# A change to a kernel

A Trainium2 kernel in Tile for eight cores. Each change is traced through the code before it is run; then its result is given, and at the end why.

## The reference

~~~python
import numpy as np
import jax
import jax.numpy as jnp
def _softmax(x, axis=-1):
    return jax.nn.softmax(x, axis=axis)
def _gelu(x):
    return jax.nn.gelu(x, approximate=True)
def _silu(x):
    return jax.nn.silu(x)
def _sigmoid(x):
    return jax.nn.sigmoid(x)
def _layernorm(x, axis=-1, eps=1e-05):
    m = jnp.mean(x, axis=axis, keepdims=True)
    v = jnp.var(x, axis=axis, keepdims=True)
    return (x - m) / jnp.sqrt(v + eps)
def _scatter_add(tgt, idx, src, axis=0):
    return tgt.at[idx].add(src)
def _segment_sum(src, seg, n):
    return jax.ops.segment_sum(src, seg, n)
kernel_name = 'mk_adj_ffn_d1_adj_r2_0ff995'
def setup_float32(seed: int=0):
    np.random.seed(seed)
    _w = jnp.asarray
    def _rec_inputs():
        import jax
        import jax.numpy as jnp
        _gk = jax.random.key(0)
        x = -0.0002928 + 1 * jax.random.normal(jax.random.fold_in(_gk, 1), (4096, 128), jnp.float32)
        _w = (1.0 + jnp.arange(4096, dtype=jnp.float32)) ** (-0.5)
        _w = _w / _w.mean()
        _pij = jnp.clip(0.00390625 * _w[:, None] * _w[None, :], 0.0, 1.0)
        _a = jax.random.uniform(jax.random.fold_in(_gk, 2), (4096, 4096)) < _pij
        _a = jnp.logical_or(_a, jnp.eye(4096, dtype=bool))
        _af = _a.astype(jnp.float32)
        _af = _af * jax.random.uniform(jax.random.fold_in(_gk, 3), (4096, 4096), jnp.float32, 0.05, 6.10351e-05)
        adj = _af
        return (x, adj)
    x, adj = _rec_inputs()
    def _L0_gnn_setup():
        import jax, jax.numpy as jnp
        import numpy as np
        N_NODES = 8192
        D_FEAT = 128
        key = jax.random.key(0)
        k1, k2, k3 = jax.random.split(key, 3)
        x = jax.random.normal(k1, (N_NODES, D_FEAT), dtype=jnp.float32)
        adj_matrix = jax.random.uniform(k2, (N_NODES, N_NODES), dtype=jnp.float32) / N_NODES
        W = jax.random.normal(k3, (D_FEAT, D_FEAT), dtype=jnp.float32) / np.sqrt(D_FEAT)
        b = jnp.zeros((D_FEAT,), dtype=jnp.float32)
        return {'x': x, 'adj_matrix': adj_matrix, 'W': W, 'b': b}
    _L0_gnn_all = _L0_gnn_setup()
    _L0_gnn_in = {k: v for k, v in _L0_gnn_all.items() if k in ('W', 'b')}
    del _L0_gnn_all
    def _L0_ffn_setup():
        import jax, jax.numpy as jnp
        import numpy as np
        D_IN, D_HID, D_OUT = (128, 256, 128)
        N_EXPERTS, TOP_K = (64, 2)
        B, S = (8, 2048)
        key = jax.random.key(0)
        ks = jax.random.split(key, 8)
        scale_in = 1.0 / np.sqrt(D_IN)
        scale_hid = 1.0 / np.sqrt(D_HID)
        return {'x': jax.random.normal(ks[0], (B, S, D_IN), dtype=jnp.float32), 'Wr': jax.random.uniform(ks[1], (D_IN, N_EXPERTS), jnp.float32, -scale_in, scale_in), 'br': jax.random.uniform(ks[2], (N_EXPERTS,), jnp.float32, -scale_in, scale_in), 'W1': jax.random.uniform(ks[3], (N_EXPERTS, D_IN, D_HID), jnp.float32, -scale_in, scale_in), 'b1': jax.random.uniform(ks[4], (N_EXPERTS, D_HID), jnp.float32, -scale_in, scale_in), 'W2': jax.random.uniform(ks[5], (N_EXPERTS, D_HID, D_OUT), jnp.float32, -scale_hid, scale_hid), 'b2': jax.random.uniform(ks[6], (N_EXPERTS, D_OUT), jnp.float32, -scale_hid, scale_hid)}
    _L0_ffn_all = _L0_ffn_setup()
    _L0_ffn_in = {k: v for k, v in _L0_ffn_all.items() if k in ('Wr', 'br', 'W1', 'b1', 'W2', 'b2')}
    del _L0_ffn_all
    return {'x': x, 'adj': adj, 'L0_gnn_W': _L0_gnn_in['W'], 'L0_gnn_b': _L0_gnn_in['b'], 'L0_ffn_Wr': _L0_ffn_in['Wr'], 'L0_ffn_br': _L0_ffn_in['br'], 'L0_ffn_W1': _L0_ffn_in['W1'], 'L0_ffn_b1': _L0_ffn_in['b1'], 'L0_ffn_W2': _L0_ffn_in['W2'], 'L0_ffn_b2': _L0_ffn_in['b2']}
def reference_float32(x, adj, L0_gnn_W, L0_gnn_b, L0_ffn_Wr, L0_ffn_br, L0_ffn_W1, L0_ffn_b1, L0_ffn_W2, L0_ffn_b2):
    import jax
    import jax.numpy as jnp
    def _L0_gnn_ref(x, adj_matrix, W, b):
        import jax, jax.numpy as jnp
        import numpy as np
        N_NODES = 8192
        D_FEAT = 128
        h = jnp.einsum('nd,ed->ne', x, W) + b
        return jnp.matmul(adj_matrix, h)
    def _L0_ffn_ref(x, Wr, br, W1, b1, W2, b2):
        import jax, jax.numpy as jnp
        import numpy as np
        D_IN, D_HID, D_OUT = (128, 256, 128)
        N_EXPERTS, TOP_K = (64, 2)
        B, S = (8, 2048)
        Bx, Sx, D = x.shape
        xf = x.reshape(-1, D)
        T = xf.shape[0]
        E = Wr.shape[1]
        logits = xf @ Wr + br
        topk_logits, topk_idx = jax.lax.top_k(logits, TOP_K)
        gates = jax.nn.softmax(topk_logits, axis=1)
        combine = jnp.zeros((T, E), xf.dtype).at[jnp.arange(T)[:, None], topk_idx].add(gates)
        out = jnp.zeros((T, W2.shape[-1]), xf.dtype)
        for e in range(E):
            h = jax.nn.relu(xf @ W1[e] + b1[e])
            y = h @ W2[e] + b2[e]
            out = out + combine[:, e:e + 1] * y
        return out.reshape(Bx, Sx, -1)
    x = x + _L0_gnn_ref(_layernorm(x, axis=-1), adj, L0_gnn_W, L0_gnn_b)
    x = x + _L0_ffn_ref(_layernorm(x, axis=-1)[None], L0_ffn_Wr, L0_ffn_br, L0_ffn_W1, L0_ffn_b1, L0_ffn_W2, L0_ffn_b2)[0]
    return x
_drawn_inputs = setup_float32
def setup_float32(seed=0):
    import zlib
    import numpy as np
    out = dict(_drawn_inputs(seed))
    spreads = {'L0_gnn_b': (0.0, 0.1)}
    factors = {'L0_ffn_b1': 3.983}
    for name, (base, spread) in spreads.items():
        noise = np.random.default_rng([zlib.crc32(name.encode()), seed]).standard_normal(out[name].shape)
        drawn = base * np.exp(spread * noise) if base else spread * noise
        out[name] = jnp.asarray(drawn.astype(out[name].dtype))
    for name, factor in factors.items():
        out[name] = (out[name] * factor).astype(out[name].dtype)
    return out
def setup_inputs():
    return {k: jnp.asarray(v).astype(jnp.bfloat16) for k, v in setup_float32(0).items()}
def reference(**inputs):
    out = reference_float32(**{k: v.astype(jnp.float32) for k, v in inputs.items()})
    return jax.tree.map(lambda v: v.astype(jnp.bfloat16), out)
~~~

## The kernel

This version passes the check below. Parts that the changes do not touch are left out, as marked.

~~~python
from contextlib import ExitStack
import numpy as np
from concourse import mybir
import concourse.bass as bass
from concourse.libnrt import CoreAddress, get_dma_mask_from_physical, logical_to_physical_core_id
C = 32
NOV = 4
BF = mybir.dt.bfloat16
F32 = mybir.dt.float32
I32 = mybir.dt.int32
U32 = mybir.dt.uint32
Alu = mybir.AluOpType
Act = mybir.ActivationFunctionType
AX = mybir.AxisListType
PE = mybir.EngineType.PE
ACT = mybir.EngineType.Activation
DVE = mybir.EngineType.DVE
POOL = mybir.EngineType.Pool
EPS = 1e-5
PAD, TAKEN = -3.0e38, 3.0e38
XCH = [(0, 4), (4, 4), (8, 8), (16, 8), (24, 8)]
LN_POOL = [6, 9, 11, 14, 17, 20, 25]
LN_DVE = [22, 23, 26, 27, 28, 29, 30, 31]
CHA = [(0, 20), (20, 12)]
CHB = [(0, 16), (16, 10), (26, 6)]
def dma_mask(arm, a, b):
    return get_dma_mask_from_physical(*(logical_to_physical_core_id(c, arm.node_id_4) for c in (a, b)))
def input_shard_spec():
    return {}
def kernel(tc, ins, outs):
# ... lines 31 to 35 left out
    with ExitStack() as es:
        cst = es.enter_context(tc.sbuf_pool(name="cst", bufs=1))
        accp = es.enter_context(tc.psum_pool(name="accp", bufs=1))
        ptp = es.enter_context(tc.psum_pool(name="ptp", bufs=2))
        def sb(name, shape, dt=F32):
            return cst.tile(shape, dt, name=name)
        Wn = sb("Wn", [128, 128], BF)
        nc.scalar.dma_start(out=Wn[:], in_=ins["L0_gnn_W"])
        WT = sb("WT", [128, 128], BF)
# ... lines 45 to 51 left out
        for k, (lo, n) in enumerate(XCH):
# ... lines 53 to 57 left out
        for h, ch in enumerate((CHA, CHB)):
            for k, (lo, n) in enumerate(ch):
                t = sb(f"at{h}{k}", [128, n, 256], BF)
                nc.sync.dma_start_transpose(out=t[:], in_=mine[h, :, lo * 128:(lo + n) * 128])
                at[h].extend(t[:, j, :] for j in range(n))
        xo = sb("xo", [128, 4, 128], BF)
        xm = x.rearrange("(s p c h) d -> c p h s d", s=2, p=128, c=8, h=2)[bass.ds(pid, 1)]
        for h in range(2):
            nc.gpsimd.dma_start(out=xo[:, 2 * h:2 * h + 2, :], in_=xm[:, :, h].rearrange("o p s d -> (o p) s d"))
        b1 = sb("b1", [128, 256], BF)
        nc.gpsimd.memset(b1[64:128, :], 0.0)
        nc.gpsimd.dma_start(out=b1[0:64, :], in_=ins["L0_ffn_b1"])
        b2 = sb("b2", [64, 128], BF)
        nc.gpsimd.dma_start(out=b2[:], in_=ins["L0_ffn_b2"])
        w1 = sb("w1", [128, 64, 256], BF)
        w2 = sb("w2", [128, 64, 256], BF)
        def load_w1(k):
            e = slice(k * 8, (k + 1) * 8)
            nc.sync.dma_start(out=w1[:, e, :], in_=ins["L0_ffn_W1"][e].rearrange("e p f -> p e f"))
        def load_w2(k, queue=nc.sync):
            e = slice(k * 8, (k + 1) * 8)
            queue.dma_start(out=w2[:, e, :],
                            in_=ins["L0_ffn_W2"][e].rearrange("e (p s) f -> p e (s f)", s=2))
        for k in range(0, 8, 2):
# ... lines 82 to 87 left out
        epsc = sb("epsc", [128, 1])
        nc.gpsimd.memset(epsc[:], EPS)
        lns = []
        for k in range(4):
            t = sb(f"ln{k}", [128, 8, 128], BF)
            nc.gpsimd.memset(t[:, :, 127:128], 1.0)
            lns.append(t)
        onesf = sb("onesf", [128, 128])
        nc.gpsimd.memset(onesf[:], 1.0)
        ones = sb("ones", [128, 128], BF)
        nc.gpsimd.tensor_copy(ones[:], onesf[:])
        ident = sb("ident", [128, 128], BF)
        nc.gpsimd.affine_select(ident[:], onesf[:], pattern=[[1, 128]], compare_op=Alu.is_equal,
                                fill=0.0, base=0, channel_multiplier=-1)
        tri = sb("tri", [128, 128], BF)
        nc.gpsimd.affine_select(tri[:], onesf[:], pattern=[[1, 128]], compare_op=Alu.is_gt,
                                fill=0.0, base=0, channel_multiplier=-1)
        io_i = sb("io_i", [128, 64], I32)
        nc.gpsimd.iota(io_i[:], pattern=[[1, 64]], base=0, channel_multiplier=0)
        iota64 = sb("iota64", [128, 64], BF)
        nc.gpsimd.tensor_copy(iota64[:], io_i[:])
        io_c = sb("io_c", [128, 1], I32)
        nc.gpsimd.iota(io_c[:], pattern=[[0, 1]], base=0, channel_multiplier=1)
        iocol = sb("iocol", [64, 1], BF)
        nc.gpsimd.tensor_copy(iocol[:], io_c[0:64])
        ic_i = sb("ic_i", [128, 4, C, 4], I32)
        nc.gpsimd.iota(ic_i[:], pattern=[[0, 4], [1, C], [0, 4]], base=1, channel_multiplier=0)
        iotac = sb("iotac", [128, 4, C, 4], BF)
        nc.gpsimd.tensor_copy(iotac[:], ic_i[:])
        iv_i = sb("iv_i", [128, C, NOV], I32)
        nc.gpsimd.iota(iv_i[:], pattern=[[1, C], [C, NOV]], base=1, channel_multiplier=0)
        iotav = sb("iotav", [128, C * NOV], BF)
        nc.gpsimd.tensor_copy(iotav[:], iv_i[:].rearrange("p c e -> p (c e)"))
        em_i = sb("em_i", [128, 2, 4], I32)
        nc.gpsimd.iota(em_i[:, 0, :], pattern=[[0, 4]], base=0, channel_multiplier=1)
        nc.gpsimd.iota(em_i[:, 1, :], pattern=[[1, 4]], base=0, channel_multiplier=0)
        emm = sb("emm", [128, 4], I32)
        nc.vector.tensor_single_scalar(emm[:], em_i[:, 0, :], 3, Alu.bitwise_and)
        emask = sb("emask", [128, 4])
        nc.vector.tensor_tensor(emask[:], emm[:], em_i[:, 1, :], Alu.is_equal)
        nc.gpsimd.memzero(every[:])
        acc = accp.tile([128, 4, 128], F32, name="acc")
        misc = accp.tile([128, 512], F32, name="misc")
        gs_ps = misc[:, 0:64].rearrange("p (g t e) -> p g t e", g=4, t=4)
        gso_ps = misc[:, 64:64 + NOV]
        cnt_ps = misc[0:64, 72:200]
        base_ps = misc[:, 200:264]
        nbr_ps = misc[:, 264:328]
        bcol_ps = misc[0:64, 328:328 + NOV]
        eb_ps = misc[0:1, 336:336 + NOV]
        rt_ps = misc[:, 344:472]
        gv_ps = misc[:, 472:472 + 4 * NOV].rearrange("p (q b) -> p q b", q=4)
        xg = accp.tile([128, 4, C, 4], F32, name="xg")
        xnh = sb("xnh", [128, 4, 128], BF)
        M = sb("M", [128, 4, 64], BF)
        G = sb("G", [128, 4, 64], BF)
        posf = sb("posf", [128, 4, 64])
        posb = sb("posb", [128, 4, 64], BF)
        P = sb("P", [128, 4, 4, 4, C, 4], BF)
        Pov = sb("Pov", [128, 2, 4, C * NOV], BF)
        gv = sb("gv", [128, 4, NOV], BF)
        PT = sb("PT", [128, 17, 4, 128], BF)
        mx = sb("mx", [128, 4, 8])
        rstd = sb("rstd2", [128, 4])
        lg = sb("lg", [128, 4, 70])
        nc.gpsimd.memset(lg[:, :, 64:70], PAD)
        lgr = sb("lgr", [128, 4, 70])
        ebase = sb("ebase", [128, 4])
        nc.gpsimd.memset(ebase[:], float(np.e))
        def build_P(g, qs):
            for q in qs:
                nc.vector.tensor_tensor(
                    P[:, g, q],
                    posb[:, q, g * 16:(g + 1) * 16].rearrange("p (t e) -> p t e", t=4).unsqueeze(2)
                    .broadcast_to([128, 4, C, 4]), iotac[:], Alu.is_equal)
        def gather(g, qs):
            for q in qs:
                nc.tensor.matmul(xg[:], xnh[:, q, :], P[:, g, q], start=(q == 0), stop=(q == 3),
                                 skip_group_check=True)
        def transposes(g, h):
            pt = ptp.tile([128, 4, 2, 128], BF, name="pt", tag="pt")
            for t in range(4):
                for r in range(2):
                    nc.tensor.transpose(pt[:, t, r, :], P[:, g, 2 * h + r, t].rearrange("p c e -> p (c e)"), ident[:])
            return g, h, pt
        def keep(g, h, pt, parts=(0, 2)):
            d = PT[:, g * 4:g * 4 + 4, 2 * h:2 * h + 2, :]
            for t in parts:
                nc.scalar.copy(d[:, t:t + 2], pt[:, t:t + 2])
        e2 = sb("e2", [128, 4])
        gg = []
        def gates_1():
            dl = sb("dl", [128, 4])
            nc.vector.tensor_tensor(dl[:], mx[:, :, 1], mx[:, :, 0], Alu.subtract)
            nc.vector.tensor_tensor(dl[:], dl[:], rstd[:], Alu.mult)
            nc.gpsimd.tensor_tensor(e2[:], ebase[:], dl[:], Alu.pow)
        def gates_2():
            den = sb("den", [128, 4])
            nc.vector.tensor_scalar(den[:], e2[:], 1.0, None, Alu.add)
            g1 = sb("g1", [128, 4])
            nc.vector.reciprocal(g1[:], den[:])
            g2 = sb("g2", [128, 4])
            nc.vector.tensor_tensor(g2[:], e2[:], g1[:], Alu.mult)
            gd = sb("gd", [128, 4])
            nc.vector.tensor_tensor(gd[:], g1[:], g2[:], Alu.subtract)
            return g2, gd
        def gates_3():
            g2, gd = gg[0]
            top = sb("top", [128, 4, 64])
            for q in range(4):
                nc.vector.tensor_scalar(top[:, q, :], lg[:, q, 0:64], mx[:, q, 0:1], gd[:, q:q + 1],
                                        Alu.is_equal, Alu.mult)
            for q in range(4):
                nc.vector.scalar_tensor_tensor(G[:, q, :], top[:, q, :], g2[:, q:q + 1], M[:, q, :],
                                               Alu.add, Alu.mult)
        nm_i = sb("nm_i", [1, 1], I32)
        eb_i = sb("eb_i", [1, NOV], I32)
        wov = sb("wov", [128, 2, NOV, 256], BF)
        ind = sb("ind", [128, NOV], BF)
        nc.gpsimd.memset(ind[64:128, :], 0.0)
        nb = sb("nb", [64, 128], BF)
        fit = sb("fit", [128, 1])
        ovt = sb("ovt", [128, 4, 64])
        ss = sb("ss", [128, 2, 4])
        def count():
            for q in range(4):
                nc.tensor.matmul(cnt_ps, M[:, q, :], ones[:], start=(q == 0), stop=(q == 3))
        def plan_blocks():
            nb_i = sb("nb_i", [64, 128], I32)
            nc.vector.tensor_scalar(nb_i[:], cnt_ps, -1.0, 0.0, Alu.add, Alu.max)
            nc.vector.tensor_single_scalar(nb_i[:], nb_i[:], 5, Alu.logical_shift_right)
            nc.vector.tensor_copy(nb[:], nb_i[:])
        def plan_bases():
            nc.tensor.matmul(base_ps, nb[:], tri[0:64, 0:64], start=True, stop=True)
            nc.tensor.matmul(nbr_ps, nb[:], ident[0:64, 0:64], start=True, stop=True)
            nc.tensor.matmul(bcol_ps, tri[0:64, 0:64], nb[:, 0:NOV], start=True, stop=True)
        def plan_owners():
            bcol = sb("bcol", [64, 2, NOV])
            nc.vector.tensor_copy(bcol[:, 0, :], bcol_ps)
            nc.vector.tensor_tensor(bcol[:, 1, :], bcol_ps, nb[:, 0:NOV], Alu.add)
            ge = sb("ge", [64, 2, NOV])
            nc.vector.tensor_tensor(ge[:], bcol[:], iota64[0:64, 0:NOV].unsqueeze(1).broadcast_to([64, 2, NOV]),
                                    Alu.is_le)
            nc.vector.tensor_tensor(ind[0:64], ge[:, 0, :], ge[:, 1, :], Alu.subtract)
        def load_owners():
            nc.tensor.matmul(eb_ps, iocol[:], ind[0:64], start=True, stop=True)
            nc.vector.tensor_copy(eb_i[:], eb_ps)
            _, ebs = nc.values_load_multi_w_load_instructions(eb_i[:], engines=[POOL], min_val=0, max_val=63)
            for k, w in enumerate(("L0_ffn_W1", "L0_ffn_W2")):
                for b in range(NOV):
                    nc.gpsimd.dma_start(out=wov[:, k, b, :],
                                        in_=ins[w][bass.ds(ebs[b], 1)].rearrange("o (p s) f -> p (o s f)", s=k + 1))
        def slots_1():
            nbr = sb("nbr", [128, 64])
            nc.vector.tensor_copy(nbr[:], nbr_ps)
            tot = sb("tot", [128, 1])
            nc.vector.tensor_reduce(tot[:], nbr[:], AX.X, Alu.add)
            mxn = sb("mxn", [128, 1])
            nc.vector.tensor_reduce(mxn[:], nbr[:], AX.X, Alu.max)
            big = sb("big", [128, 1])
            nc.vector.tensor_single_scalar(big[:], tot[:], NOV + 0.5, Alu.is_gt)
            nc.vector.tensor_tensor(nm_i[:], mxn[0:1], big[0:1], Alu.mult)
            nc.vector.tensor_scalar(fit[:], big[:], -1.0, 1.0, Alu.mult, Alu.add)
            b32 = sb("b32", [128, 64])
            nc.vector.tensor_scalar(b32[:], base_ps, float(C), float(-C), Alu.mult, Alu.add)
            nc.vector.tensor_tensor(ovt[:], posf[:], b32[:].unsqueeze(1).broadcast_to([128, 4, 64]), Alu.add)
            nc.vector.scalar_tensor_tensor(ovt[:], posf[:], C + 0.5, ovt[:], Alu.is_gt, Alu.mult)
        def slots_2():
            nc.vector.tensor_reduce(ss[:, 0, :], ovt[:], AX.X, Alu.max)
            nc.vector.tensor_reduce(ss[:, 1, :], ovt[:], AX.X, Alu.add)
            nc.vector.tensor_tensor(ss[:, 1, :], ss[:, 1, :], ss[:, 0, :], Alu.subtract)
            nc.vector.tensor_scalar(ss[:], ss[:], fit[:], None, Alu.mult)
        Po = sb("Po", [128, 4, C * NOV], BF)
        def slots_3(k, engine):
            for q in range(4):
                engine.tensor_scalar(Pov[:, k, q], iotav[:], ss[:, k, q:q + 1], None, Alu.is_equal)
        with tc.psum_pool(name="gp", bufs=1) as gp:
            YT = gp.tile([128, 4, 128], F32, name="YT")
            ZT = gp.tile([128, 512], F32, name="ZT")
            LP = gp.tile([128, 2, 4, 64], F32, name="LP")
# ... lines 268 to 294 left out
            def drain(keep):
                while len(actq) > keep:
                    dst, src, sc, bi = actq.pop(0)
                    nc.scalar.activation(dst, src, Act.Identity, bias=bi, scale=sc)
# ... lines 299 to 327 left out
            wt_ps = ptp.tile([128, 128], BF, name="wt_ps", tag="pt")
# ... lines 329 to 337 left out
            with tc.manual_schedule(engines={PE}):
                for q in range(4):
                    nc.tensor.matmul(YT[:, q, :], xo[:, q, :], ident[:], start=(q == 0), stop=False,
                                     skip_group_check=True)
            def gnn(h, lo, hi):
                for jb in range(lo, hi):
                    nc.tensor.matmul(ZT[:, h * 256:(h + 1) * 256], lns[jb // 8][:, jb % 8, :], at[h][jb],
                                     start=(jb == 0), stop=(jb == 31), skip_group_check=True)
            def x1_part(h):
# ... lines 347 to 349 left out
                nc.tensor.matmul(YT[:, q0:q0 + 2, :], WT[:], ZTs[:].rearrange("d (r p) -> d r p", r=2),
                                 start=False, stop=True, skip_group_check=True)
                for r in range(2):
                    nc.tensor.matmul(acc[:, q0 + r, :], ZTs[:, r * 128:(r + 1) * 128], WT[:], start=False, stop=False,
                                     skip_group_check=True)
                x1T = sb(f"x1T{h}", [128, 2, 128])
                nc.scalar.copy(x1T[:], YT[:, q0:q0 + 2, :])
                for r in range(2):
                    nc.tensor.matmul(lgp[:, q0 + r, :], x1T[:, r, :], Wrc[:], start=True, stop=True)
            sds = [sb(f"sd{h}", [128, 2]) for h in range(2)]
            mvs = [sb(f"mr{h}", [128, 2, 2]) for h in range(2)]
            def top_part(h):
                q0, sd, mv = 2 * h, sds[h], mvs[h]
                st = sb(f"sr{h}", [128, 2, 6])
                for r in range(2):
                    nc.vector.bn_stats(st[:, r, :], acc[:, q0 + r, :])
                for r in range(2):
                    nc.vector.bn_aggr(mv[:, r, :], st[:, r, :])
                nc.scalar.activation(sd[:], mv[:, :, 1], Act.Sqrt, bias=epsc[:])
                for r in range(2):
                    nc.vector.scalar_tensor_tensor(lg[:, q0 + r, 0:64], brb[:], sd[:, r:r + 1], lgp[:, q0 + r, :],
                                                   Alu.mult, Alu.add)
                for r in range(2):
                    nc.vector.max(mx[:, q0 + r, 0:8], lg[:, q0 + r, 0:64])
                for r in range(2):
                    nc.vector.memset(mx[:, q0 + r, 2:8], PAD)
                for r in range(2):
                    nc.vector.match_replace(out=lgr[:, q0 + r, :], in_to_replace=mx[:, q0 + r, :],
                                            in_values=lg[:, q0 + r, :], imm_value=TAKEN)
                nc.vector.tensor_tensor(M[:, q0:q0 + 2, :], lgr[:, q0:q0 + 2, 0:64], lg[:, q0:q0 + 2, 0:64],
                                        Alu.not_equal)
            def norm_part(h):
                q0, sd, mv = 2 * h, sds[h], mvs[h]
                nc.vector.reciprocal(rstd[:, q0:q0 + 2], sd[:])
                nmr = sb(f"nr{h}", [128, 2])
                nc.vector.scalar_tensor_tensor(nmr[:], mv[:, :, 0], -1.0, rstd[:, q0:q0 + 2], Alu.mult, Alu.mult)
                for r in range(2):
                    nc.scalar.activation(xnh[:, q0 + r, :], acc[:, q0 + r, :], Act.Identity, bias=nmr[:, r:r + 1],
                                         scale=rstd[:, q0 + r:q0 + r + 1])
            def place_before():
                for r in range(2):
                    nc.tensor.matmul(pos[:, 2:4, :], ones[:],
                                     M[:, r, :].unsqueeze(1).broadcast_to([128, 2, 64]),
                                     start=(r == 0), stop=False, skip_group_check=True)
            def place(h, between=lambda: None):
                q0 = 2 * h
                if h == 0:
                    nc.tensor.matmul(pos[:, 0:2, :], tri[:], M[:, 0:2, :], start=True, stop=False,
                                     skip_group_check=True)
                    nc.tensor.matmul(pos[:, 1, :], ones[:], M[:, 0, :], start=False, stop=True,
                                     skip_group_check=True)
                else:
                    nc.tensor.matmul(pos[:, 2:4, :], tri[:], M[:, 2:4, :], start=False, stop=False,
                                     skip_group_check=True)
                    nc.tensor.matmul(pos[:, 3, :], ones[:], M[:, 2, :], start=False, stop=True,
                                     skip_group_check=True)
                between()
                nc.vector.scalar_tensor_tensor(posb[:, q0:q0 + 2, :], pos[:, q0:q0 + 2, :], 1.0, M[:, q0:q0 + 2, :],
                                               Alu.add, Alu.mult)
            def place_f(h):
                q0 = 2 * h
                nc.vector.scalar_tensor_tensor(posf[:, q0:q0 + 2, :], pos[:, q0:q0 + 2, :], 1.0, M[:, q0:q0 + 2, :],
                                               Alu.add, Alu.mult)
            def busy(bank, n):
                for _ in range(n):
                    nc.tensor.matmul(bank[:], ident[:], iotac[:], start=True, stop=True, skip_group_check=True)
            with tc.manual_schedule(engines={ACT, DVE, PE}):
                busy(xg, 12)
                gnn(0, 0, 32)
                busy(xg, 2)
                x1_part(0)
                top_part(0)
                norm_part(0)
                busy(xg, 2)
                gnn(1, 0, 11)
                place(0)
# ... lines 426 to 446 left out
                gates_1()
        ms = es.enter_context(tc.sbuf_pool(name="ms", bufs=2))
        gsl = sb("gsl", [128, 17])
        def gate_slots(*gs):
            for g in gs:
                for t in range(4):
                    tt = g * 4 + t
                    for q in range(4):
                        nc.tensor.matmul(gs_ps[:, g, t, :], P[:, g, q, t].rearrange("p c e -> p (c e)"),
                                         G[:, q, tt * 4:tt * 4 + 4], start=(q == 0), stop=(q == 3))
        def gate_sums(*gs):
            g, n = gs[0], len(gs)
            gsm = ms.tile([128, 4 * n, 4], F32, name="gsm", tag=f"gsm{n}")
            nc.vector.tensor_tensor(gsm[:], gs_ps[:, g:g + n].rearrange("p g t e -> p (g t) e"),
                                    emask[:].unsqueeze(1).broadcast_to([128, 4 * n, 4]), Alu.mult)
            nc.vector.tensor_reduce(gsl[:, g * 4:(g + n) * 4], gsm[:], AX.X, Alu.add)
        def take(nt, parts=1):
            xgs = ms.tile([128, 4, C, 4], BF, name="xgs", tag="xgs")
            n = nt // parts
            for t in range(0, nt, n):
                nc.scalar.copy(xgs[:, t:t + n], xg[:, t:t + n])
            return xgs
        def up(zp, nt, xgs, sel, lhs, between=lambda: None):
            hs = []
            for s in range(2):
                z = zp.tile([128, 4, C, 4], F32, name="z", tag=f"z{s}")
                nc.tensor.matmul(z[:, 0:nt], b1[:, s::2],
                                 sel.rearrange("p (t e) -> p t e", e=4).unsqueeze(2).broadcast_to([128, nt, C, 4]),
                                 start=True, stop=False, skip_group_check=True)
                for t in range(nt):
                    for i in range(4):
                        nc.tensor.matmul(z[:, t, :, i], lhs(w1, t * 4 + i, s, True), xgs[:, t, :, i],
                                         start=False, stop=(t == nt - 1 and i == 3), skip_group_check=True)
                h = ms.tile([128, 4, C, 4], BF, name="h", tag=f"h{s}")
                if s == 0:
                    nc.scalar.activation(h[:, 0:nt], z[:, 0:nt], Act.Relu)
                    between()
                else:
                    nc.vector.tensor_scalar(h[:, 0:nt], z[:, 0:nt], 0.0, None, Alu.max)
                hs.append(h)
            return hs
        def down(zp, nt, hs, lhs, halves=False):
            yTs = ms.tile([128, 4, C * 4], BF, name="yTs", tag="yTs")
            step = nt // 2 if halves else nt
            for lo in range(0, nt, step):
                yT = zp.tile([128, 4, C, 4], F32, name="yT", tag="z0" if lo else "yT")
                for s in range(2):
                    for t in range(step):
                        for i in range(4):
                            nc.tensor.matmul(yT[:, t, :, i], lhs(w2, (lo + t) * 4 + i, s, False), hs[s][:, lo + t, :, i],
                                             start=(s == 0 and t == 0 and i == 0),
                                             stop=(s == 1 and t == step - 1 and i == 3), skip_group_check=True)
                nc.scalar.copy(yTs[:, lo:lo + step], yT[:, 0:step].rearrange("p t c e -> p t (c e)"))
            return yTs
        def turn(nt, yTs, t0, halves=False):
            ys = ms.tile([128, 4, 128], BF, name="ys", tag="ys")
            step = nt // 2 if halves else nt
            for lo in range(0, nt, step):
                yp = ptp.tile([128, 4, 128], BF, name="yp", tag="pt")
                for t in range(step):
                    nc.tensor.transpose(yp[:, t, :], yTs[:, lo + t, :], ident[:])
                nc.vector.tensor_tensor(ys[:, lo:lo + step], yp[:, 0:step],
                                        gsl[:, t0 + lo:t0 + lo + step].unsqueeze(2).broadcast_to([128, step, 128]),
                                        Alu.mult)
            return ys
        def combine(nt, ys, t0, lo=0):
            for t in range(lo, nt):
                for q in range(4):
                    nc.tensor.matmul(acc[:, q, :], PT[:, t0 + t, q, :], ys[:, t, :], start=False, stop=False,
                                     skip_group_check=True)
        def static_lhs(g):
            def f(w, i, s, strided):
                return w[:, g * 16 + i, s::2] if strided else w[:, g * 16 + i, s * 128:(s + 1) * 128]
            return f
        def b2_turn():
            gt = ptp.tile([64, 4, 128], BF, name="gt", tag="pt")
            for q in range(4):
                nc.tensor.transpose(gt[:, q, :], G[:, q, :], ident[:])
            gts = sb("gts", [64, 4, 128], BF)
            nc.scalar.copy(gts[:], gt[:])
            return gts
        def b2_add(gts):
            for q in range(4):
                nc.tensor.matmul(acc[:, q, :], gts[:, q, :], b2[:], start=False, stop=False, skip_group_check=True)
        def ov_turn():
            pt = ptp.tile([128, 4, 128], BF, name="pto", tag="pt")
            for q in range(4):
                nc.tensor.transpose(pt[:, q, :], Po[:, q, :], ident[:])
            nc.scalar.copy(PT[:, 16], pt[:])
        def gate_owners(gts):
            for q in range(4):
                nc.tensor.matmul(gv_ps[:, q], gts[:, q, :], ind[0:64, :], start=True, stop=True)
            nc.vector.tensor_copy(gv[:], gv_ps)
        def ov_gates():
            for q in range(4):
                nc.tensor.matmul(gso_ps, Po[:, q, :], gv[:, q, :], start=(q == 0), stop=(q == 3))
            gso = sb("gso", [128, 4])
            nc.vector.tensor_tensor(gso[:], gso_ps, emask[:], Alu.mult)
            nc.vector.tensor_reduce(gsl[:, 16:17], gso[:], AX.X, Alu.add)
        def ov_lhs(w, i, s, strided):
            return wov[:, 0, i, s::2] if strided else wov[:, 1, i, s * 128:(s + 1) * 128]
        def ov_gather():
            for q in range(4):
                nc.tensor.matmul(xg[:, 0].rearrange("p c e -> p (c e)"), xnh[:, q, :], Po[:, q],
                                 start=(q == 0), stop=(q == 3))
        def sel(g):
            return ident[:, g * 16:(g + 1) * 16]
        with tc.psum_pool(name="zp", bufs=1) as zp, tc.manual_schedule(engines={ACT, DVE, PE}):
            xgs = take(4, parts=2)
            keep(*p3a)
            build_P(1, (2, 3))
            plan_blocks()
            gg.append(gates_2())
            hs = up(zp, 4, xgs, sel(0), static_lhs(0))
            plan_bases()
            gather(1, range(4))
            xgs = take(4)
            p0b = transposes(0, 1)
            keep(*p0b)
            plan_owners()
            gates_3()
            build_P(2, (2, 3))
            yTs = down(zp, 4, hs, static_lhs(0))
            load_owners()
            hs = up(zp, 4, xgs, sel(1), static_lhs(1))
            p1b = transposes(1, 1)
            gate_slots(0)
            gate_sums(0)
            ys0 = turn(4, yTs, 0)
            gather(2, range(4))
            xgs = take(4)
            keep(*p1b)
            slots_1()
            yTs = down(zp, 4, hs, static_lhs(1))
            slots_2()
            slots_3(1, nc.gpsimd)
            slots_3(0, nc.vector)
            combine(4, ys0, 0)
            hs = up(zp, 4, xgs, sel(2), static_lhs(2))
            p2b = transposes(2, 1)
            keep(*p2b)
            gate_slots(1)
            gate_sums(1)
            ys1 = turn(4, yTs, 4)
            load_w2(6, nc.scalar)
            load_w2(7, nc.scalar)
            nc.vector.tensor_tensor(Po[:], Pov[:, 0], Pov[:, 1], Alu.add)
            build_P(3, (2, 3))
            yTs2 = down(zp, 4, hs, static_lhs(2))
            gts = b2_turn()
            combine(4, ys1, 4)
            ov_gather()
            xgs = take(1)
            b2_add(gts)
            ov_turn()
            gather(3, range(4))
            xgs3 = take(4)
            gate_slots(2, 3)
            gate_owners(gts)
            gate_sums(2, 3)
            hs = up(zp, 1, xgs, ind[:], ov_lhs)
            ys2 = turn(4, yTs2, 8)
            p3b = transposes(3, 1)
            keep(*p3b)
            ov_gates()
            hs3 = up(zp, 4, xgs3, sel(3), static_lhs(3))
            yTs = down(zp, 1, hs, ov_lhs)
            combine(2, ys2, 8)
            yTs3 = down(zp, 4, hs3, static_lhs(3), halves=True)
            ysv = turn(1, yTs, 16)
            combine(4, ys2, 8, 2)
            ys3 = turn(4, yTs3, 12, halves=True)
            combine(1, ysv, 16)
            combine(4, ys3, 12)
            nm = nc.values_load(nm_i[:], min_val=0, max_val=63)
        loop = tc.For_i(0, nm, 1, iteration_sync="reg_based", keep_semaphores=True)
        with loop:
            with tc.psum_pool(name="zq", bufs=1) as zp, tc.manual_schedule(engines={ACT, DVE, PE}):
                nc.vector.tensor_scalar(posf[:], posf[:], float(C), None, Alu.subtract)
                nc.vector.tensor_copy(posb[:], posf[:])
                for g in range(4):
                    build_P(g, range(4))
                    keep(*transposes(g, 0))
                    keep(*transposes(g, 1))
                    gate_slots(g)
                    gate_sums(g)
                    gather(g, range(4))
                    xgs = take(4)
                    hs = up(zp, 4, xgs, ident[:, g * 16:(g + 1) * 16], static_lhs(g))
                    yTs = down(zp, 4, hs, static_lhs(g))
                    ys = turn(4, yTs, g * 4)
                    combine(4, ys, g * 4)
        fin = sb("fin", [128, 2, 256], BF)
        nc.scalar.copy(fin[:, 0, :].rearrange("p (h d) -> p h d", h=2), acc[:, 0::2, :])
        nc.scalar.copy(fin[:, 1, :].rearrange("p (h d) -> p h d", h=2), acc[:, 1::2, :])
        with tc.collective(replica_groups=[list(range(8))], shared_outs=[every[:]], sems=2) as cc:
            for arm in tc.SwitchCoreId([mybir.EngineType.Pool]):
                rank = arm.logical % 8
                first = arm.logical - rank
                if rank == 0:
                    cc.wait_entry_barrier(synchronizes=[every[:]])
                    for h in range(2):
                        due = sum(dma_mask(arm, first + r, first).bit_count() for r in range(1, 8))
                        cc.wait_inc(cc.sems[h], due, acquire=[every[:, h]])
                else:
                    to = CoreAddress.from_physical(logical_to_physical_core_id(first, arm.node_id_4))
                    for h in range(2):
# ... lines 654 to 661 left out
~~~

## The check

Each version is built for the chip and then run in the instruction-level simulator with its race detector on. The run must end, and the outputs must be finite and agree with the reference within bounds. A version can fail by a data race, a semaphore race, a deadlock, NaN or inf, wrong values, a read of memory that it has not written, or a refusal by the build. The simulator fills memory that was never written with NaN and refuses most reads of bytes that still belong to an earlier tile. Tile gives a tile its slot at its first write; tiles of one tag take their slots in the order in which the code first writes them, while other ready work may be reordered; a deadlock over slots is found when the kernel is built.

## Change 1, to the kernel above

~~~diff
--- before.py
+++ after.py
@@ -110,19 +110,19 @@
         nc.gpsimd.iota(io_c[:], pattern=[[0, 1]], base=0, channel_multiplier=1)
         iocol = sb("iocol", [64, 1], BF)
         nc.gpsimd.tensor_copy(iocol[:], io_c[0:64])
-        ic_i = sb("ic_i", [128, 4, C, 4], I32)
-        nc.gpsimd.iota(ic_i[:], pattern=[[0, 4], [1, C], [0, 4]], base=1, channel_multiplier=0)
-        iotac = sb("iotac", [128, 4, C, 4], BF)
+        ic_i = sb("ic_i", [128, 4, 4, C], I32)
+        nc.gpsimd.iota(ic_i[:], pattern=[[0, 4], [0, 4], [1, C]], base=1, channel_multiplier=0)
+        iotac = sb("iotac", [128, 4, 4, C], BF)
         nc.gpsimd.tensor_copy(iotac[:], ic_i[:])
-        iv_i = sb("iv_i", [128, C, NOV], I32)
-        nc.gpsimd.iota(iv_i[:], pattern=[[1, C], [C, NOV]], base=1, channel_multiplier=0)
+        iv_i = sb("iv_i", [128, C * NOV], I32)
+        nc.gpsimd.iota(iv_i[:], pattern=[[1, C * NOV]], base=1, channel_multiplier=0)
         iotav = sb("iotav", [128, C * NOV], BF)
-        nc.gpsimd.tensor_copy(iotav[:], iv_i[:].rearrange("p c e -> p (c e)"))
+        nc.gpsimd.tensor_copy(iotav[:], iv_i[:])
         em_i = sb("em_i", [128, 2, 4], I32)
         nc.gpsimd.iota(em_i[:, 0, :], pattern=[[0, 4]], base=0, channel_multiplier=1)
         nc.gpsimd.iota(em_i[:, 1, :], pattern=[[1, 4]], base=0, channel_multiplier=0)
         emm = sb("emm", [128, 4], I32)
-        nc.vector.tensor_single_scalar(emm[:], em_i[:, 0, :], 3, Alu.bitwise_and)
+        nc.vector.tensor_single_scalar(emm[:], em_i[:, 0, :], 5, Alu.logical_shift_right)
         emask = sb("emask", [128, 4])
         nc.vector.tensor_tensor(emask[:], emm[:], em_i[:, 1, :], Alu.is_equal)
         nc.gpsimd.memzero(every[:])
@@ -137,13 +137,13 @@
         eb_ps = misc[0:1, 336:336 + NOV]
         rt_ps = misc[:, 344:472]
         gv_ps = misc[:, 472:472 + 4 * NOV].rearrange("p (q b) -> p q b", q=4)
-        xg = accp.tile([128, 4, C, 4], F32, name="xg")
+        xg = accp.tile([128, 4, 4, C], F32, name="xg")
         xnh = sb("xnh", [128, 4, 128], BF)
         M = sb("M", [128, 4, 64], BF)
         G = sb("G", [128, 4, 64], BF)
         posf = sb("posf", [128, 4, 64])
-        posb = sb("posb", [128, 4, 64], BF)
-        P = sb("P", [128, 4, 4, 4, C, 4], BF)
+        posb = sb("posb", [128, 4, 64, 2], BF)
+        P = sb("P", [128, 4, 4, 4, 4, C], BF)
         Pov = sb("Pov", [128, 2, 4, C * NOV], BF)
         gv = sb("gv", [128, 4, NOV], BF)
         PT = sb("PT", [128, 17, 4, 128], BF)
@@ -157,9 +157,9 @@
         def build_P(g, qs):
             for q in qs:
                 nc.vector.tensor_tensor(
-                    P[:, g, q],
-                    posb[:, q, g * 16:(g + 1) * 16].rearrange("p (t e) -> p t e", t=4).unsqueeze(2)
-                    .broadcast_to([128, 4, C, 4]), iotac[:], Alu.is_equal)
+                    P[:, g, q].rearrange("p t e (c two) -> p (t e) c two", two=2),
+                    posb[:, q, g * 16:(g + 1) * 16].unsqueeze(2).broadcast_to([128, 16, C // 2, 2]),
+                    iotac[:].rearrange("p t e (c two) -> p (t e) c two", two=2), Alu.is_equal)
         def gather(g, qs):
             for q in qs:
                 nc.tensor.matmul(xg[:], xnh[:, q, :], P[:, g, q], start=(q == 0), stop=(q == 3),
@@ -168,7 +168,7 @@
             pt = ptp.tile([128, 4, 2, 128], BF, name="pt", tag="pt")
             for t in range(4):
                 for r in range(2):
-                    nc.tensor.transpose(pt[:, t, r, :], P[:, g, 2 * h + r, t].rearrange("p c e -> p (c e)"), ident[:])
+                    nc.tensor.transpose(pt[:, t, r, :], P[:, g, 2 * h + r, t].rearrange("p e c -> p (e c)"), ident[:])
             return g, h, pt
         def keep(g, h, pt, parts=(0, 2)):
             d = PT[:, g * 4:g * 4 + 4, 2 * h:2 * h + 2, :]
@@ -404,7 +404,9 @@
                     nc.tensor.matmul(pos[:, 3, :], ones[:], M[:, 2, :], start=False, stop=True,
                                      skip_group_check=True)
                 between()
-                nc.vector.scalar_tensor_tensor(posb[:, q0:q0 + 2, :], pos[:, q0:q0 + 2, :], 1.0, M[:, q0:q0 + 2, :],
+                two = [128, 2, 64, 2]
+                nc.vector.scalar_tensor_tensor(posb[:, q0:q0 + 2], pos[:, q0:q0 + 2, :].unsqueeze(3).broadcast_to(two),
+                                               1.0, M[:, q0:q0 + 2, :].unsqueeze(3).broadcast_to(two),
                                                Alu.add, Alu.mult)
             def place_f(h):
                 q0 = 2 * h
@@ -452,7 +454,7 @@
                 for t in range(4):
                     tt = g * 4 + t
                     for q in range(4):
-                        nc.tensor.matmul(gs_ps[:, g, t, :], P[:, g, q, t].rearrange("p c e -> p (c e)"),
+                        nc.tensor.matmul(gs_ps[:, g, t, :], P[:, g, q, t].rearrange("p e c -> p (e c)"),
                                          G[:, q, tt * 4:tt * 4 + 4], start=(q == 0), stop=(q == 3))
         def gate_sums(*gs):
             g, n = gs[0], len(gs)
@@ -461,7 +463,7 @@
                                     emask[:].unsqueeze(1).broadcast_to([128, 4 * n, 4]), Alu.mult)
             nc.vector.tensor_reduce(gsl[:, g * 4:(g + n) * 4], gsm[:], AX.X, Alu.add)
         def take(nt, parts=1):
-            xgs = ms.tile([128, 4, C, 4], BF, name="xgs", tag="xgs")
+            xgs = ms.tile([128, 4, 4, C], BF, name="xgs", tag="xgs")
             n = nt // parts
             for t in range(0, nt, n):
                 nc.scalar.copy(xgs[:, t:t + n], xg[:, t:t + n])
@@ -469,15 +471,15 @@
         def up(zp, nt, xgs, sel, lhs, between=lambda: None):
             hs = []
             for s in range(2):
-                z = zp.tile([128, 4, C, 4], F32, name="z", tag=f"z{s}")
+                z = zp.tile([128, 4, 4, C], F32, name="z", tag=f"z{s}")
                 nc.tensor.matmul(z[:, 0:nt], b1[:, s::2],
-                                 sel.rearrange("p (t e) -> p t e", e=4).unsqueeze(2).broadcast_to([128, nt, C, 4]),
+                                 sel.rearrange("p (t e) -> p t e", e=4).unsqueeze(3).broadcast_to([128, nt, 4, C]),
                                  start=True, stop=False, skip_group_check=True)
                 for t in range(nt):
                     for i in range(4):
-                        nc.tensor.matmul(z[:, t, :, i], lhs(w1, t * 4 + i, s, True), xgs[:, t, :, i],
+                        nc.tensor.matmul(z[:, t, i], lhs(w1, t * 4 + i, s, True), xgs[:, t, i],
                                          start=False, stop=(t == nt - 1 and i == 3), skip_group_check=True)
-                h = ms.tile([128, 4, C, 4], BF, name="h", tag=f"h{s}")
+                h = ms.tile([128, 4, 4, C], BF, name="h", tag=f"h{s}")
                 if s == 0:
                     nc.scalar.activation(h[:, 0:nt], z[:, 0:nt], Act.Relu)
                     between()
@@ -485,27 +487,18 @@
                     nc.vector.tensor_scalar(h[:, 0:nt], z[:, 0:nt], 0.0, None, Alu.max)
                 hs.append(h)
             return hs
-        def down(zp, nt, hs, lhs, halves=False):
-            yTs = ms.tile([128, 4, C * 4], BF, name="yTs", tag="yTs")
-            step = nt // 2 if halves else nt
-            for lo in range(0, nt, step):
-                yT = zp.tile([128, 4, C, 4], F32, name="yT", tag="z0" if lo else "yT")
-                for s in range(2):
-                    for t in range(step):
-                        for i in range(4):
-                            nc.tensor.matmul(yT[:, t, :, i], lhs(w2, (lo + t) * 4 + i, s, False), hs[s][:, lo + t, :, i],
-                                             start=(s == 0 and t == 0 and i == 0),
-                                             stop=(s == 1 and t == step - 1 and i == 3), skip_group_check=True)
-                nc.scalar.copy(yTs[:, lo:lo + step], yT[:, 0:step].rearrange("p t c e -> p t (c e)"))
-            return yTs
-        def turn(nt, yTs, t0, halves=False):
+        def down(zp, nt, hs, lhs, t0, halves=False):
             ys = ms.tile([128, 4, 128], BF, name="ys", tag="ys")
             step = nt // 2 if halves else nt
             for lo in range(0, nt, step):
-                yp = ptp.tile([128, 4, 128], BF, name="yp", tag="pt")
+                y = zp.tile([128, 4, 128], F32, name="y", tag="z0" if lo else "y")
                 for t in range(step):
-                    nc.tensor.transpose(yp[:, t, :], yTs[:, lo + t, :], ident[:])
-                nc.vector.tensor_tensor(ys[:, lo:lo + step], yp[:, 0:step],
+                    for s in range(2):
+                        for i in range(4):
+                            nc.tensor.matmul(y[32 * i:32 * (i + 1), t, :], hs[s][:, lo + t, i],
+                                             lhs(w2, (lo + t) * 4 + i, s, False), start=(s == 0 and t == 0),
+                                             stop=(s == 1 and t == step - 1), skip_group_check=True)
+                nc.vector.tensor_tensor(ys[:, lo:lo + step], y[:, 0:step],
                                         gsl[:, t0 + lo:t0 + lo + step].unsqueeze(2).broadcast_to([128, step, 128]),
                                         Alu.mult)
             return ys
@@ -547,7 +540,7 @@
             return wov[:, 0, i, s::2] if strided else wov[:, 1, i, s * 128:(s + 1) * 128]
         def ov_gather():
             for q in range(4):
-                nc.tensor.matmul(xg[:, 0].rearrange("p c e -> p (c e)"), xnh[:, q, :], Po[:, q],
+                nc.tensor.matmul(xg[:, 0].rearrange("p e c -> p (e c)"), xnh[:, q, :], Po[:, q],
                                  start=(q == 0), stop=(q == 3))
         def sel(g):
             return ident[:, g * 16:(g + 1) * 16]
@@ -566,18 +559,19 @@
             plan_owners()
             gates_3()
             build_P(2, (2, 3))
-            yTs = down(zp, 4, hs, static_lhs(0))
+            gate_slots(0)
+            gate_sums(0)
+            ys0 = down(zp, 4, hs, static_lhs(0), 0)
             load_owners()
             hs = up(zp, 4, xgs, sel(1), static_lhs(1))
             p1b = transposes(1, 1)
-            gate_slots(0)
-            gate_sums(0)
-            ys0 = turn(4, yTs, 0)
             gather(2, range(4))
             xgs = take(4)
             keep(*p1b)
             slots_1()
-            yTs = down(zp, 4, hs, static_lhs(1))
+            gate_slots(1)
+            gate_sums(1)
+            ys1 = down(zp, 4, hs, static_lhs(1), 4)
             slots_2()
             slots_3(1, nc.gpsimd)
             slots_3(0, nc.vector)
@@ -585,37 +579,32 @@
             hs = up(zp, 4, xgs, sel(2), static_lhs(2))
             p2b = transposes(2, 1)
             keep(*p2b)
-            gate_slots(1)
-            gate_sums(1)
-            ys1 = turn(4, yTs, 4)
             load_w2(6, nc.scalar)
             load_w2(7, nc.scalar)
+            gate_slots(2)
+            gate_sums(2)
+            combine(4, ys1, 4)
+            ys2 = down(zp, 4, hs, static_lhs(2), 8)
             nc.vector.tensor_tensor(Po[:], Pov[:, 0], Pov[:, 1], Alu.add)
             build_P(3, (2, 3))
-            yTs2 = down(zp, 4, hs, static_lhs(2))
             gts = b2_turn()
-            combine(4, ys1, 4)
             ov_gather()
             xgs = take(1)
             b2_add(gts)
             ov_turn()
             gather(3, range(4))
             xgs3 = take(4)
-            gate_slots(2, 3)
+            gate_slots(3)
             gate_owners(gts)
-            gate_sums(2, 3)
+            gate_sums(3)
             hs = up(zp, 1, xgs, ind[:], ov_lhs)
-            ys2 = turn(4, yTs2, 8)
             p3b = transposes(3, 1)
             keep(*p3b)
             ov_gates()
             hs3 = up(zp, 4, xgs3, sel(3), static_lhs(3))
-            yTs = down(zp, 1, hs, ov_lhs)
-            combine(2, ys2, 8)
-            yTs3 = down(zp, 4, hs3, static_lhs(3), halves=True)
-            ysv = turn(1, yTs, 16)
-            combine(4, ys2, 8, 2)
-            ys3 = turn(4, yTs3, 12, halves=True)
+            ysv = down(zp, 1, hs, ov_lhs, 16)
+            combine(4, ys2, 8)
+            ys3 = down(zp, 4, hs3, static_lhs(3), 12, halves=True)
             combine(1, ysv, 16)
             combine(4, ys3, 12)
             nm = nc.values_load(nm_i[:], min_val=0, max_val=63)
@@ -623,7 +612,7 @@
         with loop:
             with tc.psum_pool(name="zq", bufs=1) as zp, tc.manual_schedule(engines={ACT, DVE, PE}):
                 nc.vector.tensor_scalar(posf[:], posf[:], float(C), None, Alu.subtract)
-                nc.vector.tensor_copy(posb[:], posf[:])
+                nc.vector.tensor_copy(posb[:], posf[:].unsqueeze(3).broadcast_to([128, 4, 64, 2]))
                 for g in range(4):
                     build_P(g, range(4))
                     keep(*transposes(g, 0))
@@ -633,8 +622,7 @@
                     gather(g, range(4))
                     xgs = take(4)
                     hs = up(zp, 4, xgs, ident[:, g * 16:(g + 1) * 16], static_lhs(g))
-                    yTs = down(zp, 4, hs, static_lhs(g))
-                    ys = turn(4, yTs, g * 4)
+                    ys = down(zp, 4, hs, static_lhs(g), g * 4)
                     combine(4, ys, g * 4)
         fin = sb("fin", [128, 2, 256], BF)
         nc.scalar.copy(fin[:, 0, :].rearrange("p (h d) -> p h d", h=2), acc[:, 0::2, :])
~~~

### Trace

1. The diff in order.
- Constants: `ic_i`/`iotac` go from (t, c, e) to (t, e, c); `iv_i` becomes flat 1..128; `emm` becomes `>> 5` instead of `& 3`.
- `xg`, `P` reordered to (e, c); `posb` gains a trailing dimension of 2.
- `build_P`: new three-dimension views with a pair innermost.
- `transposes`, `gate_slots`, `ov_gather`: rearrange strings follow the new order.
- `place` and the loop's copy write `posb` twice per value.
- `take`, `up`: reordered shapes, `z[:, t, i]`, `unsqueeze(3)`.
- `down` and `turn` merge: `h` becomes stationary, the output goes to `y[32*i:32*(i+1), t, :]`, PSUM tag `y` replaces `yT`; SBUF tag `yTs` goes, and `yp` leaves tag `pt`.
- Schedule: `gate_slots`/`gate_sums` move ahead of each `down`; `combine(4, ys1, 4)` goes before the third `down`; `combine(4, ys2, 8)` is whole again.

2. Slot numbering. `ic_i` has pattern `[[0, 4], [0, 4], [1, C]]`, base 1, so element (t, e, c) holds c+1: 1 at c=0, 17 at c=16, 32 at c=31. Slot row is e*32+c, and its expert is row>>5: rows 0, 31, 32, 127 give 0, 0, 1, 3. `emask` compares that with columns 0..3, so it agrees. The int32 shift has the form already used on `nb_i`.

3. Overflow slots. The old `iv_i` put 1+c+32e at (c, e). The new one puts position+1 at position e*32+c, which is the same value at the reordered place. `ss` is untouched, and values to 128 are exact in bf16. `ov_gather` writes `xg[:, 0]` as (e c), and after `take(1)` `up` reads `xgs[:, 0, i]` as block i, with `wov[:, 0, i]`. Consistent.

4. `build_P` for g=3, q=2. Output `P[:, 3, 2]` viewed as [128, 16, 16, 2] is 512 contiguous elements. `posb[:, 2, 48:64]` is [128, 16, 2]; `unsqueeze(2)` and broadcast give steps (2, 0, 1). Index (te, c, two) compares the position of expert 48+te with 2c+two+1. All three shapes match. Does someone write both copies? `place` writes `posb[:, q0:q0 + 2]` as [128, 2, 64, 2], with `pos` and `M` repeated through a zero last step, and place(0) covers q 0..1, place(1) q 2..3. The place(1) call is in left-out lines, but its body is the printed one. In the loop, `tensor_copy(posb[:], ...)` writes all 512 values. In `place` only `pos` is in PSUM, so the Trainium skill's limit of one PSUM tensor input for VectorE holds, and the output is in SBUF.

5. `up`. The bias matmul's moving view is [128, nt, 4, C] with expert varying over e and constant over c, matching `z[:, 0:nt]`. It starts the whole used part; the per-expert matmuls `z[:, t, i]` accumulate 32 columns at (t*4+i)*32. For nt=1, `ind[:]` is [128, 4], giving [128, 1, 4, C]. Rows 64..127 of `ind` and `b1` are zeroed, so nothing unwritten is read.

6. `down` algebra. The stationary operand `hs[s][:, lo + t, i]` is [128, 32] and the moving `w2` slice [128, 128], so the product is 32 slots by 128 outputs. Hidden unit 2p+s is used by `b1[:, s::2]`, the `s::2` columns of `w1`, and `w2`'s `(p s)` split. The result lands on rows 32i..32i+31, the rows `PT` uses for that expert. The old transpose is therefore not needed.

7. Do four starts in one bank clear each other's partial sums? For t=0, s=0 the starts go to i=0,1,2,3, on partitions 0, 32, 64, 96. The Trainium skill's PSUM page states that a `first_mm` clears one bank times the quadrants written; M=32 is exactly one quadrant, so start i=1 leaves quadrant 0 alone. Then t=0, s=1 adds. At t=1, s=0 there is no start; columns 128..255 have clear bits, so it overwrites, and s=1 adds. At t=3 columns 384..511 go the same way. A stale bank owner does not matter since each quadrant was cleared. For nt=1 only `y[:, 0:1]` is read. Each output is 128 columns inside one 2 KiB bank.

8. Is output at partition 96 legal? The Trainium skill's TensorE page allows output column tiles at 0/32/64/96. The operands span all rows, so there are no different row tiles, and different column tiles may share a bank. How the builder derives the tile position is not printed; the shape itself is legal.

9. PSUM space: `accp` 3 banks, `ptp` 2, `zp` z0, z1, y 3: eight, as before. SBUF: `posb` grows 512 bytes per partition, `yTs` frees 2 × 1024. No suspicion remains.

10. Does `ys` with two slots deadlock? First writes: ys0 slot 0, ys1 slot 1, ys2 slot 0, ysv slot 1, ys3 slot 0. ys2 needs `combine(4, ys0, 0)`, on PE before the third `down`. ysv needs `combine(4, ys1, 4)`, earlier too. ys3 needs `combine(4, ys2, 8)`, which precedes the last `down` on PE. No cycle.

11. Tags y, z0, h. The second `down` waits for the ys0 multiply, which on DVE waits only for `gate_sums(0)` and the first `down`. In the last `down`, lo=2 takes z0 after hs3's Relu has read it; both code orders agree. `h` slots: hs3 takes the slot of hs2, whose `down` is already on PE.

12. Moved gates. `gate_slots(0)` now precedes the first `down`; `G` comes from `gates_3()` before it on DVE, and P[0] was needed by `transposes(0, 1)`. `gate_slots(1)` needs P[1], complete since `gather(1, range(4))`. `gate_slots(2)` follows `gather(2, ...)`; `gate_slots(3)` follows `build_P(3, (2, 3))`. Each `gate_sums(g)` writes gsl[4g:4g+4] before that group's multiply; `ov_gates()` writes column 16 before ysv. In the loop both come before `down` also.

13. `misc` bank: moving gates between `plan_bases` and `slots_1` clears bits over `base_ps` and `nbr_ps`, but the data stays and no later matmul adds to them. Each gate group closes q=0..3 in succession. Dependencies on the bank are Tile's.

14. `pt` rotation without `yp`: p1b, p2b, gts, pto, p3b each reuse a slot whose reader on ACT stands earlier (p3a or equivalent, p0b, p1b, p2b, gts). PE's wait on `keep` never needs later PE work: `keep(*p1b)` follows `take(4)` of gather 2, and that gather is before the next transpose. `combine` for each group comes after both `keep`s (the first halves were in left-out lines, unchanged). Closed.

15. Weighing. Every consumer was moved to (e, c): P, PT, xg, z, h, gates, overflow. The riskiest access is `y[32*i:32*(i+1), t, :]` with a start per quadrant, closed by `start=(s == 0 and t == 0)` inside a loop that gives each quadrant its own first matmul. Residual doubt is a builder rule on 32-column outputs. The forecast is a pass.

Verdict before the run: it passes the check (chance of passing: 86 in 100).

### Result

The version passed the check.

## Why change 1 passed

A near version gave wrong values:

~~~text
AssertionError: relative error 1.707224e-01 > 2e-2
assert 0.17072240591345708 < 0.02
~~~

From that version to this one (the hunks that bear on the fault; 5 others are left out):

~~~diff
--- before.py
+++ after.py
@@ -111,12 +111,12 @@
         iocol = sb("iocol", [64, 1], BF)
         nc.gpsimd.tensor_copy(iocol[:], io_c[0:64])
-        ic_i = sb("ic_i", [128, 4, C, 4], I32)
-        nc.gpsimd.iota(ic_i[:], pattern=[[0, 4], [1, C], [0, 4]], base=1, channel_multiplier=0)
-        iotac = sb("iotac", [128, 4, C, 4], BF)
+        ic_i = sb("ic_i", [128, 4, 4, C], I32)
+        nc.gpsimd.iota(ic_i[:], pattern=[[0, 4], [0, 4], [1, C]], base=1, channel_multiplier=0)
+        iotac = sb("iotac", [128, 4, 4, C], BF)
         nc.gpsimd.tensor_copy(iotac[:], ic_i[:])
-        iv_i = sb("iv_i", [128, C, NOV], I32)
-        nc.gpsimd.iota(iv_i[:], pattern=[[1, C], [C, NOV]], base=1, channel_multiplier=0)
+        iv_i = sb("iv_i", [128, C * NOV], I32)
+        nc.gpsimd.iota(iv_i[:], pattern=[[1, C * NOV]], base=1, channel_multiplier=0)
         iotav = sb("iotav", [128, C * NOV], BF)
-        nc.gpsimd.tensor_copy(iotav[:], iv_i[:].rearrange("p c e -> p (c e)"))
+        nc.gpsimd.tensor_copy(iotav[:], iv_i[:])
         em_i = sb("em_i", [128, 2, 4], I32)
         nc.gpsimd.iota(em_i[:, 0, :], pattern=[[0, 4]], base=0, channel_multiplier=1)
@@ -138,11 +138,11 @@
         rt_ps = misc[:, 344:472]
         gv_ps = misc[:, 472:472 + 4 * NOV].rearrange("p (q b) -> p q b", q=4)
-        xg = accp.tile([128, 4, C, 4], F32, name="xg")
+        xg = accp.tile([128, 4, 4, C], F32, name="xg")
         xnh = sb("xnh", [128, 4, 128], BF)
         M = sb("M", [128, 4, 64], BF)
         G = sb("G", [128, 4, 64], BF)
         posf = sb("posf", [128, 4, 64])
-        posb = sb("posb", [128, 4, 64], BF)
-        P = sb("P", [128, 4, 4, 4, C, 4], BF)
+        posb = sb("posb", [128, 4, 64, 2], BF)
+        P = sb("P", [128, 4, 4, 4, 4, C], BF)
         Pov = sb("Pov", [128, 2, 4, C * NOV], BF)
         gv = sb("gv", [128, 4, NOV], BF)
@@ -158,7 +158,7 @@
             for q in qs:
                 nc.vector.tensor_tensor(
-                    P[:, g, q],
-                    posb[:, q, g * 16:(g + 1) * 16].rearrange("p (t e) -> p t e", t=4).unsqueeze(2)
-                    .broadcast_to([128, 4, C, 4]), iotac[:], Alu.is_equal)
+                    P[:, g, q].rearrange("p t e (c two) -> p (t e) c two", two=2),
+                    posb[:, q, g * 16:(g + 1) * 16].unsqueeze(2).broadcast_to([128, 16, C // 2, 2]),
+                    iotac[:].rearrange("p t e (c two) -> p (t e) c two", two=2), Alu.is_equal)
         def gather(g, qs):
             for q in qs:
@@ -169,5 +169,5 @@
             for t in range(4):
                 for r in range(2):
-                    nc.tensor.transpose(pt[:, t, r, :], P[:, g, 2 * h + r, t].rearrange("p c e -> p (c e)"), ident[:])
+                    nc.tensor.transpose(pt[:, t, r, :], P[:, g, 2 * h + r, t].rearrange("p e c -> p (e c)"), ident[:])
             return g, h, pt
         def keep(g, h, pt, parts=(0, 2)):
@@ -453,5 +455,5 @@
                     tt = g * 4 + t
                     for q in range(4):
-                        nc.tensor.matmul(gs_ps[:, g, t, :], P[:, g, q, t].rearrange("p c e -> p (c e)"),
+                        nc.tensor.matmul(gs_ps[:, g, t, :], P[:, g, q, t].rearrange("p e c -> p (e c)"),
                                          G[:, q, tt * 4:tt * 4 + 4], start=(q == 0), stop=(q == 3))
         def gate_sums(*gs):
@@ -494,5 +496,5 @@
                     for s in range(2):
                         for i in range(4):
-                            nc.tensor.matmul(y[32 * i:32 * (i + 1), t, :], hs[s][:, lo + t, :, i],
+                            nc.tensor.matmul(y[32 * i:32 * (i + 1), t, :], hs[s][:, lo + t, i],
                                              lhs(w2, (lo + t) * 4 + i, s, False), start=(s == 0 and t == 0),
                                              stop=(s == 1 and t == step - 1), skip_group_check=True)
~~~

The place that could break is the numbering of the 128 slot rows. The merged `down` writes expert i to `y[32 * i:32 * (i + 1), t, :]`, so row 32e+c holds slot c of expert e, and the old transpose, whose row order followed `P`, is gone. `PT`, the gates and `emask` (`>> 5`, in both versions) must use that order. `P` as `[128, 4, 4, 4, 4, C]`, with `iotac` and `iotav` in (e, c) order, keeps it; `transposes` and `gate_slots` flatten `"p e c -> p (e c)"`.

The near version already has `down` into row blocks but still takes `hs[s][:, lo + t, :, i]` and flattens `"p c e -> p (c e)"`, so `PT` and gate rows mean 4c+e. Row 1 of `PT` is then expert 1, slot 0, while row 1 of `y` is expert 0, slot 1; `emask` also picks column 0 there. Row 32 of `PT` is expert 0, slot 8, while `y` holds expert 1, slot 0. Most rows then carry a gate of 0, because the token that `PT` names did not choose the expert that `emask` picks, and most of the others add that expert's output for a different token: finite, relative error 0.1707 against 0.02. The message names no line; the code decides it, and the pairing is near certain. The deciding rule is the code's: producer and consumers of a row must share one numbering.

That the four quadrant starts are safe comes from the PSUM skill page.

The trace in hindsight. Steps 2, 3 and 6 decide it: row 32e+c, `>> 5` and `PT` agree. Step 15 ranks the quadrant starts as riskiest; the near run shows the numbering was the sharper risk.

Step 12, "P[0] was needed by `transposes(0, 1)`", is short: that call reads q 2 and 3, while `gate_slots(0)` reads q 0 to 3; the rest was built in left-out lines.

Step 13, "moving gates between `plan_bases` and `slots_1`": `gate_slots(0)` already stood between them before the change.

Steps 4, 12 and 14 lean on left-out lines (the `place(1)` call, first halves, `p3a`). The pass settles the doubt on 32-column outputs at partitions 32, 64 and 96 for the builder; a chip run is not run.

To carry over. When a transpose is removed and a matmul writes its result straight to row blocks, check that every one-hot, gate mask and scatter indexing those rows uses the same row numbering.
